# A change to a kernel

A Trainium2 kernel in raw Bass. Each change is traced through the code before it is run; then its result is given, and at the end why.

## The inputs

From the reference program:

~~~python
kernel_name = 'mk_pixart_seq_d4_seqx_r8_c75a26'
~~~

The reference program's inputs, by name, type and shape:

~~~text
x: float32 [16, 256, 128]
ctx_1024: float32 [16, 1601, 128]
cond_1024: float32 [16, 128]
L0_xcond_Wq: float32 [128, 128]
L0_xcond_bq: float32 [128]
L0_xcond_Wkv: float32 [128, 256]
L0_xcond_bkv: float32 [256]
L0_xcond_Wp: float32 [128, 128]
L0_xcond_bp: float32 [128]
L0_xcond_Wss_q: float32 [128, 256]
L0_xcond_bss_q: float32 [256]
L0_xcond_Wss_kv: float32 [128, 256]
L0_xcond_bss_kv: float32 [256]
L1_xcond_adaln_w: float32 [128, 768]
L1_xcond_adaln_b: float32 [768]
L1_xcond_qkv_w: float32 [128, 384]
L1_xcond_qkv_b: float32 [384]
L1_xcond_sa_proj_w: float32 [128, 128]
L1_xcond_sa_proj_b: float32 [128]
L1_xcond_q_w: float32 [128, 128]
L1_xcond_q_b: float32 [128]
L1_xcond_kv_w: float32 [128, 256]
L1_xcond_kv_b: float32 [256]
L1_xcond_ca_proj_w: float32 [128, 128]
L1_xcond_ca_proj_b: float32 [128]
L1_xcond_fc1_w: float32 [128, 512]
L1_xcond_fc1_b: float32 [512]
L1_xcond_fc2_w: float32 [512, 128]
L1_xcond_fc2_b: float32 [128]
L2_xcond_W_mod: float32 [128, 768]
L2_xcond_b_mod: float32 [768]
L2_xcond_W_qkv: float32 [128, 384]
L2_xcond_b_qkv: float32 [384]
L2_xcond_W_proj: float32 [128, 128]
L2_xcond_b_proj: float32 [128]
L2_xcond_W_qc: float32 [128, 128]
L2_xcond_b_qc: float32 [128]
L2_xcond_W_kvc: float32 [128, 256]
L2_xcond_b_kvc: float32 [256]
L2_xcond_W_cproj: float32 [128, 128]
L2_xcond_b_cproj: float32 [128]
L2_xcond_W_mlp1: float32 [128, 512]
L2_xcond_b_mlp1: float32 [512]
L2_xcond_W_mlp2: float32 [512, 128]
L2_xcond_b_mlp2: float32 [128]
L3_xcond_ln_gamma: float32 [128]
L3_xcond_ln_beta: float32 [128]
L3_xcond_Wq: float32 [128, 128]
L3_xcond_Wk: float32 [128, 128]
L3_xcond_Wv: float32 [128, 128]
L3_xcond_router_W: float32 [384, 3]
L3_xcond_router_b: float32 [3]
L3_xcond_e_w1: float32 [3, 384, 256]
L3_xcond_e_b1: float32 [3, 256]
L3_xcond_e_w2: float32 [3, 256, 128]
L3_xcond_e_b2: float32 [3, 128]
L3_xcond_gate_w1: float32 [384, 128]
L3_xcond_gate_b1: float32 [128]
L3_xcond_gate_w2: float32 [128, 128]
L3_xcond_gate_b2: float32 [128]
L3_xcond_out_w: float32 [128, 128]
L3_xcond_out_b: float32 [128]
~~~

## The kernel

This version passes the check below. Parts that the changes do not touch are left out, as marked.

~~~python
import numpy as np
import concourse.bass as bass
from concourse import mybir
from contextlib import ExitStack
B, N, D = 16, 256, 128
S = 1601
H, HD = 16, 8
G = 4
NG = H // G
R9 = 9 * HD
MR = 96
SCALE = float(HD) ** -0.5
# ... lines 13 to 15 left out
FULL = S // 128
# ... lines 17 to 19 left out
CROSS_TILES = [128] * FULL + [LAST]
# ... lines 21 to 26 left out
ATT = ["a0", "s1", "c1", "s2", "c2"]
# ... lines 28 to 32 left out
    cols, at = {}, 0
# ... lines 34 to 42 left out
    last, at3 = {}, 0
# ... lines 44 to 46 left out
        last[name] = (at3, n)
        at3 += n
    return cols, at, last, at3
COLS, NW, COLS3, NW3 = _columns()
# ... lines 51 to 61 left out
        self.name, self.before = name, before
# ... lines 63 to 117 left out
        self.ph, self.b, self.prev, self.nxt, self.misc = ph, b, prev, nxt, misc
# ... lines 119 to 141 left out
    last = B - 1
# ... lines 143 to 164 left out
class LastPhase:
    def __init__(self, start):
# ... lines 167 to 170 left out
        one = dict.fromkeys("""l_query l_shift l_shift_high l_shift_low l_rows l_rowed l_heads l_sum l_recip l_spread
            l_weighed l_ev l_evidence l_logits l_logit l_lmax l_lsub l_lexp l_lsum l_lrec l_prob""".split(), 1)
        nt = len(CROSS_TILES)
        one.update(l_max=2 * len(CHUNKS), l_maxed=2 * len(CHUNKS), l_scores=nt, l_probs=nt, l_pv=nt, l_acc=nt, l_pb=2,
                   l_pbc=2)
        self.c = Count({}, one, B)
        two = dict.fromkeys("""l_biases l_g2 l_tanh l_gate l_out l_delta l_stream""".split(), 1)
        two.update(l_hidden=7, l_silu=7, l_expert=3, l_w=3, l_routed=3)
# ... lines 179 to 191 left out
def build(nc, xT, ctxN, ctxT, wmod, wmain, w3, outT, phases):
# ... lines 193 to 198 left out
    plan = []
    for name in phases:
        before = plan[-1] if plan and isinstance(plan[-1], Phase) else None
        plan.append(Phase(name, start, before) if name in ATT else
                    MlpPhase(name, start) if name in MLP else LastPhase(start))
# ... lines 204 to 206 left out
    for k, ph in enumerate(plan):
# ... lines 208 to 210 left out
        ph.misc_after = misc
# ... lines 212 to 214 left out
    with ctx:
        def sb(name, shape, dt):
            return ctx.enter_context(nc.sbuf_tensor(name, shape, dt))
        sems = {}
        def sem(name):
            if name not in sems:
                sems[name] = ctx.enter_context(nc.semaphore(name))
            return sems[name]
# ... lines 223 to 225 left out
        X = sb("X", [D, B * N], f32)
        W = sb("W", [128, NW], f32)
        MODT = sb("MODT", [D, NMOD * B], f32)
        KP = [sb("KP%d" % g, [128, G * S], bf16) for g in range(NG)]
        QP = [sb("QP%d" % g, [128, G * N], bf16) for g in range(NG)]
        VA = [sb("VA%d" % k, [128, len(CROSS_TILES), G, HD + 1], f32) for k in range(2)]
        VN = sb("VN", [128, len(CROSS_TILES), D], f32)
        P = [sb("P%d" % k, [128, G * N], f32) for k in range(2)]
        CN = sb("CN", [128, len(CROSS_TILES), D], f32)
# ... lines 235 to 244 left out
        BPT = sb("BPT", [D, len(ATT)], f32)
# ... lines 246 to 254 left out
        CL = sb("CL", [128, len(CROSS_TILES)], f32)
# ... lines 256 to 264 left out
        bank = [ctx.enter_context(nc.psum_tensor("bank%d" % k, [128, 512], f32)) for k in range(8)]
        SC, OB, MB, MISC = bank[0:2], bank[2:4], bank[4:7], bank[7]
# ... lines 267 to 269 left out
        def w(name, k=0, n=None):
            at, width = COLS[name]
            return W[:, at + k:at + (width if n is None else k + n)]
# ... lines 273 to 276 left out
        def wait_apart(eng, name, n):
            eng.wait_ge(sem(name), n)
            eng.sem_inc(sem("passed"), 1)
# ... lines 280 to 283 left out
        def before(ph):
# ... lines 285 to 318 left out
        def mlp_tensor(pe, ph):
            at = ph.c.at
            stream_ready(pe, before(ph))
            with pe.Fori(0, B // 4) as q:
# ... lines 323 to 326 left out
                for k in range(2):
                    pe.wait_ge(sem("mlp_squared"), at("mlp_squared", q * 2, k + 1))
                    nc.tensor.matmul(bank[2 + k][:, :], w("mean"), SQS[k], start=True, stop=True).then_inc(
# ... lines 330 to 342 left out
        def mlp_scalar(act, ph):
            at = ph.c.at
            with act.Fori(0, B // 4) as q:
# ... lines 346 to 348 left out
                for k in range(2):
                    act.wait_ge(sem("mlp_var"), at("mlp_var", q * 2, k + 1))
                    nc.scalar.activation(LGS[k], bank[2 + k][:, :], ACT.Ln, bias=w("eps6")).then_inc(
# ... lines 352 to 355 left out
            with act.Fori(0, B // 2) as i:
                for c in range(4):
                    act.wait_ge(sem("mlp_hidden"), at("mlp_hidden", i, c + 1))
                    nc.scalar.activation(HM[c], bank[2 + c][:, :], ACT.Gelu_apprx_tanh,
                                         bias=w(ph.name + "b1", c, 1)).then_inc(sem("mlp_act"), 1)
            nc.scalar.preload_act_table_set(LN_EXP)
        def mlp_vector(dve, ph):
            at = ph.c.at
            with dve.Fori(0, B // 4) as q:
                for k in range(2):
                    dve.wait_ge(sem("mlp_mean"), at("mlp_mean", q * 2, k + 1))
                    nc.vector.tensor_tensor(XCS[k], X[:, ds(q * 4 * N + k * 2 * N, 2 * N)], bank[k][:, :],
                                            ALU.subtract).then_inc(sem("mlp_centered"), 1)
                for k in range(2):
# ... lines 370 to 372 left out
                    for r in range(2):
                        b = q * 4 + (2 * k + r)
                        last = nc.vector.tensor_scalar(XMA[:, ds(b * N, N)], XNS[k][:, r * N:(r + 1) * N],
                                                       modcol(ph.mod[0], b), modcol(ph.mod[1], b), ALU.mult, ALU.add)
                    last.then_inc(sem("mlp_normed"), 1)
                dve.wait_ge(sem("mlp_normed"), at("mlp_normed", q * 2, 2))
            with dve.Fori(0, B // 2) as i:
                dve.wait_ge(sem("mlp_out"), at("mlp_out", i, 1))
                for r in range(2):
                    last = nc.vector.tensor_scalar(XC[:, r * N:(r + 1) * N], bank[6][:, r * N:(r + 1) * N],
                                                   w(ph.name + "b2"), modcol(ph.gate, i * 2 + r), ALU.add, ALU.mult)
                last.then_inc(sem("mlp_gated"), 1)
                dve.wait_ge(sem("mlp_gated"), at("mlp_gated", i, 1))
                nc.vector.tensor_tensor(X[:, ds(i * 2 * N, 2 * N)], X[:, ds(i * 2 * N, 2 * N)], XC[:, :],
                                        ALU.add).then_inc(sem("stream_done"), 1)
# ... lines 388 to 390 left out
        def last_sync(sp, ph):
            at, at2 = ph.c.at, ph.c2.at
            def load(b, r):
                sp.dma_start(CTX_T[r][:, 0:S], ctxT[ds(b, 1)].rearrange("o d s -> (o d) s")).then_inc(
                    sem("l_ctxT%d" % r), 16)
                sp.dma_start(CTX_N[r][:, 0:FULL, :], ctxN[ds(b, 1), 0:FULL * 128, :].rearrange(
                    "o (t p) d -> (o p) t d", p=128)).then_inc(sem("l_ctx%d" % r), 16)
                sp.dma_start(CTX_N[r][0:LAST, FULL, :], ctxN[ds(b, 1), FULL * 128:S, :].rearrange(
                    "o p d -> (o p) d")).then_inc(sem("l_ctx%d" % r), 16)
            def store(i):
                sp.wait_ge(sem("l_stream"), at2("l_stream", i, 1))
                sp.dma_start(outT[:, ds(i * 2 * N, 2 * N)], X[:, ds(i * 2 * N, 2 * N)]).then_inc(
                    sem("out_stored"), 16)
            c2 = [p for p in plan if isinstance(p, Phase)][-1]
            stream_ready(sp, c2)
            for r in range(2):
                load(r, r)
            for r in range(2):
                sp.wait_ge(sem("l_pv"), at("l_pv", r, len(CROSS_TILES)))
                load(2 + r, r)
            with sp.Fori(1, B // 2 - 1) as i:
                for r in range(2):
                    sp.wait_ge(sem("l_pv"), at("l_pv", i * 2 + r, len(CROSS_TILES)))
# ... lines 414 to 417 left out
            sp.wait_ge(sem("out_stored"), 16 * (B // 2))
        def last_tensor(pe, ph):
            at, at2 = ph.c.at, ph.c2.at
            stream_ready(pe, before(ph))
            pe.wait_ge(sem("last_weights"), 32)
            for u in range(7):
                for_anchor = w3c("ew1", (2 * E3 + u // 2) * 2 * D + (u % 2) * D, D) if u < 6 else w3c("gw1", 2 * D, D)
                nc.tensor.matmul(bank[0][:, u * B:(u + 1) * B], for_anchor, COND, start=True, stop=True)
            for b in range(B):
                last = nc.tensor.matmul(bank[1][:, b * E3:(b + 1) * E3], COND[:, b:b + 1].to_broadcast([D, 128]),
# ... lines 428 to 430 left out
            def norms(q):
                at0 = ph.c0.at
                pe.wait_ge(sem("l_centered"), at0("l_centered", q * 2, 0))
                for k in range(2):
                    nc.tensor.matmul(bank[k][:, :], w("mean"), X[:, ds(q * 4 * N + k * 2 * N, 2 * N)], start=True,
                                     stop=True).then_inc(sem("l_mean"), 1)
                for name, after, first in (("l_var", "l_squared", 2), ("l_q", "l_normed", 4), ("l_k", "l_qf", 6)):
                    for k in range(2):
# ... lines 439 to 441 left out
                        nc.tensor.matmul(bank[first + k][:, :], lhsT, rhs, start=True, stop=True).then_inc(
# ... lines 443 to 459 left out
            def tail(b, r, t):
                if t == ph.tail["sum"]:
                    pe.wait_ge(sem("l_acc"), at("l_acc", b, len(CROSS_TILES)))
                    wait(pe, "l_pbc", at("l_pbc", b, 0))
                    for qt in range(2):
                        last = nc.tensor.matmul(MISC[:, qt:qt + 1], ACC[r][:, qt * 128:(qt + 1) * 128], w("one"),
# ... lines 466 to 499 left out
            def step(b, r, prev, ahead):
                kn, kT = CTX_N[r], CTX_T[r]
                for t in range(len(CROSS_TILES) + 1):
# ... lines 503 to 512 left out
                    if t:
# ... lines 514 to 517 left out
                        nc.tensor.matmul(OB[0][:, 0:N], kn[0:kt, t - 1, :], P[v % 2][0:kt, 0:N], start=(t == 1),
# ... lines 519 to 525 left out
            def experts(i):
# ... lines 527 to 529 left out
                for u in range(7):
                    for k, src in ((0, NX), (1, EV)):
                        wt = w3c("ew1", (k * E3 + u // 2) * 2 * D + (u % 2) * D, D) if u < 6 else w3c("gw1", k * D, D)
                        last = nc.tensor.matmul(bank[u][:, :], wt, src[:, :], start=(k == 0), stop=(k == 1))
                    last.then_inc(sem("l_hidden"), 1)
                for e in range(E3):
                    pe.wait_ge(sem("l_silu"), at2("l_silu", i, 2 * e + 2))
                    for k in range(2):
                        last = nc.tensor.matmul(bank[(7, 0, 1)[e]][:, :], w3c("ew2", (2 * e + k) * D, D), HID[2 * e + k],
# ... lines 539 to 541 left out
                nc.tensor.matmul(bank[3][:, :], w3c("gw2"), HID[6], start=True, stop=True).then_inc(sem("l_g2"), 1)
                pe.wait_ge(sem("l_routed"), at2("l_routed", i, 3))
                nc.tensor.matmul(bank[4][:, :], w3c("ow"), XN[:, :], start=True, stop=True).then_inc(sem("l_out"), 1)
# ... lines 545 to 554 left out
        def last_scalar(act, ph):
            at, at2 = ph.c.at, ph.c2.at
            def one(at, b, name, after, k, *args, **kw):
                act.wait_ge(sem(after), at(after, b, k))
                nc.scalar.activation(*args, **kw).then_inc(sem(name), 1)
            def norms(q):
                at0 = ph.c0.at
                for k in range(2):
                    one(at0, q * 2, "l_squared", "l_centered", k + 1, SQS[k], XCS[k], ACT.Square)
                for k in range(2):
                    one(at0, q * 2, "l_log", "l_var", k + 1, LGS[k], bank[2 + k][:, :], ACT.Ln, bias=w("eps5"))
                    one(at0, q * 2, "l_rstd", "l_log", k + 1, RSTDS[k], LGS[k], ACT.Exp, scale=-0.5)
                for k in range(2):
                    one(at0, q * 2, "l_qf", "l_q", k + 1, XMS[k], bank[4 + k][:, :], ACT.Copy)
            def row(b, r):
                one(at, b, "l_rowed", "l_rows", 1, ROW[r][:, :], MB[2][0:2, 0:N], ACT.Copy)
            def tail(b, r, t):
                half = slice(r * N, (r + 1) * N)
                if t == ph.tail["ev"]:
                    one(at, b, "l_evidence", "l_ev", 1, EV[:, half], MISC[:, 0:N], ACT.Copy)
                elif t == ph.tail["logits"]:
                    one(at, b, "l_lexp", "l_lsub", 1, LT[:, 2, :], LT[:, 1, :], ACT.Exp)
                elif t == ph.tail["pb0"]:
                    one(at, b, "l_pbc", "l_pb", 1, PB[:, 0:2, half], MISC[:, :].rearrange("p (e q) -> p e q", e=2),
                        ACT.Copy)
                elif t == ph.tail["pb1"]:
                    one(at, b, "l_pbc", "l_pb", 2, PB[:, 2, half], MISC[:, 0:N], ACT.Copy)
            def step(b, r, prev, ahead):
                for t, kt in enumerate(CROSS_TILES):
# ... lines 584 to 586 left out
                    one(at, b, "l_probs", "l_scores", t + 1, P[v % 2][0:kt, 0:N], SC[v % 2][0:kt, 0:N], ACT.Exp,
# ... lines 588 to 591 left out
                one(at, b, "l_heads", "l_pv", len(CROSS_TILES), OBS, OB[0][:, 0:N], ACT.Copy)
                if ahead:
                    row(b + 1, 1 - r)
            def experts(i):
                nc.scalar.preload_act_table(ACT.Silu)
                act.wait_ge(sem("l_biases"), at2("l_biases", i, 1))
                for u in range(7):
                    act.wait_ge(sem("l_hidden"), at2("l_hidden", i, u + 1))
                    for r in range(2):
                        last = nc.scalar.activation(HID[u][:, r * N:(r + 1) * N], bank[u][:, r * N:(r + 1) * N],
# ... lines 602 to 604 left out
                nc.scalar.activation(LG[:, :], bank[3][:, :], ACT.Tanh, bias=HGB[:, :], scale=0.5).then_inc(
# ... lines 606 to 614 left out
        def last_vector(dve, ph):
            at, at2 = ph.c.at, ph.c2.at
            dve.wait_ge(sem("l_anchor"), 1)
            nc.vector.tensor_tensor(EA[:, 0:6 * B].rearrange("p (u b) -> p u b", b=B),
                                    bank[0][:, 0:6 * B].rearrange("p (u b) -> p u b", b=B),
                                    w3c("eb1").unsqueeze(2).to_broadcast([D, 6, B]), ALU.add)
            nc.vector.tensor_scalar(EA[:, 6 * B:7 * B], bank[0][:, 6 * B:7 * B], w3c("gb1"), None, ALU.add)
            nc.vector.tensor_tensor(RA[:, :].rearrange("p (b e) -> p b e", e=E3),
                                    bank[1][:, 0:B * E3].rearrange("p (b e) -> p b e", e=E3),
                                    w3c("rb").unsqueeze(1).to_broadcast([D, B, E3]), ALU.add)
# ... lines 625 to 627 left out
            def norms(q):
                def after(name, k):
                    dve.wait_ge(sem(name), ph.c0.at(name, q * 2, k + 1))
                for k in range(2):
                    after("l_mean", k)
                    nc.vector.tensor_tensor(XCS[k], X[:, ds(q * 4 * N + k * 2 * N, 2 * N)], bank[k][:, :],
                                            ALU.subtract).then_inc(sem("l_centered"), 1)
                for k in range(2):
# ... lines 636 to 638 left out
                    nc.vector.tensor_scalar(XMA[:, ds(q * 4 * N + k * 2 * N, 2 * N)], XNS[k], w3c("gamma"),
                                            w3c("beta"), ALU.mult, ALU.add).then_inc(sem("l_normed"), 1)
                for k in range(2):
                    after("l_k", k)
                    nc.vector.tensor_scalar(QKA[:, ds(q * 4 * N + k * 2 * N, 2 * N)], bank[6 + k][:, :], 1.0, None,
# ... lines 644 to 649 left out
            def maximum(b, r, j):
                qt, c = j // len(CHUNKS), j % len(CHUNKS)
                after_b(b, "l_max", j + 1)
                nc.vector.tensor_reduce(MX[:, qt, c:c + 1], MB[j % 3][:, 0:CHUNKS[c][1]], AX.X, ALU.max).then_inc(
                    sem("l_maxed"), 1)
            def shifts(b, r):
                after_b(b, "l_maxed", 2 * len(CHUNKS))
                nc.vector.tensor_reduce(NMF[:, 0:2], MX[:, 0:2, :], AX.X, ALU.max, negate=True).then_inc(
# ... lines 658 to 663 left out
            def tail(b, r, t):
# ... lines 665 to 674 left out
                elif t == ph.tail["logits"]:
                    after("l_logits")
                    nc.vector.tensor_tensor(LT[:, 0, :].rearrange("p (t e) -> p t e", e=E3),
                                            MISC[:, 0:2 * E3].rearrange("p (t e) -> p t e", e=E3),
                                            RA[:, ds(b * E3, E3)].unsqueeze(1).to_broadcast([128, 2, E3]),
                                            ALU.add).then_inc(sem("l_logit"), 1)
                    after("l_logit")
                    nc.vector.tensor_reduce(LT[:, 3, 0:2], LT[:, 0, :].rearrange("p (t e) -> p t e", e=E3), AX.X,
# ... lines 683 to 688 left out
                elif t == ph.tail["logits"] + 1:
                    after("l_lexp")
                    nc.vector.tensor_reduce(LT[:, 3, 2:4], LT[:, 2, :].rearrange("p (t e) -> p t e", e=E3), AX.X,
                                            ALU.add).then_inc(sem("l_lsum"), 1)
# ... lines 693 to 699 left out
            def step(b, r, prev, ahead):
# ... lines 701 to 704 left out
                for t, kt in enumerate(CROSS_TILES):
# ... lines 706 to 709 left out
                    else:
                        after_b(b, "l_acc", t)
                        nc.vector.tensor_tensor(ACC[r][0:kt, :], ACC[r][0:kt, :], P[v % 2][0:kt, 0:N],
                                                ALU.add).then_inc(sem("l_acc"), 1)
# ... lines 714 to 719 left out
            def experts(i):
                nc.vector.tensor_scalar(EAP[:, :, :], EA[:, :].rearrange("p (u b) -> p u b", b=B)[:, :, ds(i * 2, 2)],
                                        1.0, None, ALU.mult).then_inc(sem("l_biases"), 1)
                for e in range(E3):
                    dve.wait_ge(sem("l_expert"), at2("l_expert", i, e + 1))
                    dst = XN if e == 0 else (XC, XM)[e - 1]
                    nc.vector.scalar_tensor_tensor(out=dst[:, :], in0=bank[(7, 0, 1)[e]][:, :], scalar=w3c("eb2", e, 1),
                                                   in1=PB[:, e, :], op0=ALU.add, op1=ALU.mult).then_inc(sem("l_w"), 1)
                dve.wait_ge(sem("l_w"), at2("l_w", i, 3))
                nc.vector.tensor_tensor(XC[:, :], XC[:, :], XM[:, :], ALU.add).then_inc(sem("l_routed"), 1)
                dve.wait_ge(sem("l_routed"), at2("l_routed", i, 1))
                nc.vector.tensor_tensor(XN[:, :], XN[:, :], XC[:, :], ALU.add).then_inc(sem("l_routed"), 2)
                dve.wait_ge(sem("l_tanh"), at2("l_tanh", i, 1))
                nc.vector.tensor_scalar(RSTD[:, :], LG[:, :], 0.5, 0.5, ALU.mult, ALU.add).then_inc(sem("l_gate"), 1)
                dve.wait_ge(sem("l_gate"), at2("l_gate", i, 1))
                dve.wait_ge(sem("l_out"), at2("l_out", i, 1))
                nc.vector.scalar_tensor_tensor(out=XC[:, :], in0=bank[4][:, :], scalar=w3c("ob"), in1=RSTD[:, :],
                                               op0=ALU.add, op1=ALU.mult).then_inc(sem("l_delta"), 1)
                dve.wait_ge(sem("l_delta"), at2("l_delta", i, 1))
                nc.vector.tensor_tensor(X[:, ds(i * 2 * N, 2 * N)], X[:, ds(i * 2 * N, 2 * N)], XC[:, :],
                                        ALU.add).then_inc(sem("l_stream"), 1)
# ... lines 741 to 748 left out
            ph.run(dve, step, experts)
            for t in range(len(CROSS_TILES)):
                tail(B - 1, 1, t)
            experts(B // 2 - 1)
        block = ctx.enter_context(nc.Block())
# ... lines 754 to 761 stand in the diff
                if ph.cross:
                    wait(sp, "misc_full", el.misc)
                    if ph.raw:
                        sp.dma_start(CT[:, 0:S], ctxT[ds(b, 1)].rearrange("o d s -> (o d) s")).then_inc(
                            sem("ctx_loaded"), 16)
                    else:
                        sp.dma_start(CN[:, 0:FULL, :], ctxN[ds(b, 1), 0:FULL * 128, :].rearrange(
# ... lines 769 to 774 stand in the diff
                sp.dma_start(scr_q.rearrange("a d h q -> (d h) a q"), QS[:, :, :]).then_inc(sem("split_stored"), 16)
                kscr = scr_k if ph.cross else scr_ks
                for made, k0, n in ph.key_stores:
                    sp.wait_ge(sem("low_done"), at("low_done", b, made))
                    sp.dma_start(kscr[:, :, k0:k0 + n].rearrange("(r d) h k -> (d h) r k", r=3),
                                 KS[:, :, k0:k0 + n]).then_inc(sem("split_stored"), 16)
# ... lines 781 to 786 stand in the diff
                    sp.dma_start(KP[g][0:R9, 0:G * ph.nk], kscr[:, G * g:G * g + G, :].rearrange(
                        "r h k -> r (h k)").unsqueeze(0).to_broadcast([3, 3 * HD, G * ph.nk])).then_inc(
                        sem("packed_loaded%d" % g), 16)
                    for a in range(3):
                        sp.dma_start(QP[g][24 * a:24 * a + 24, :], scr_q[a, :, G * g:G * g + G, :].rearrange(
                            "d h q -> d (h q)").unsqueeze(0).to_broadcast([3, HD, G * N])).then_inc(
                            sem("packed_loaded%d" % g), 16)
            sp.wait_ge(sem("cleared"), 1)
            for ph in plan:
                if isinstance(ph, Phase):
                    if ph.el["before"]:
                        prepare(ph.el["before"])
                    prepare(ph.el["first"])
                    with sp.Fori(1, B - 1) as i:
# ... lines 801 to 803 left out
                    if ph.name == "c2" and "l3" in phases:
                        stream_ready(sp, ph)
                        sp.dma_start(W3A, w3[:, 0:SPLIT3]).then_inc(sem("last_weights"), 16)
                        sp.dma_start(W3B, w3[:, SPLIT3:NW3]).then_inc(sem("last_weights"), 16)
                elif isinstance(ph, LastPhase):
                    last_sync(sp, ph)
            if not isinstance(plan[-1], LastPhase):
                stream_ready(sp, plan[-1])
                sp.dma_start(outT, X[:, :]).then_inc(sem("out_stored"), 16)
                sp.wait_ge(sem("out_stored"), 16)
        @block.tensor
        def _(pe):
            pe.wait_ge(sem("wmod_loaded"), 16)
            pe.wait_ge(sem("cond_done"), 1)
            for k in range(NMOD):
                last = nc.tensor.matmul(MISC[:, k * B:(k + 1) * B], WM[:, k * D:(k + 1) * D], CND[:, 2 * B:3 * B],
# ... lines 820 to 835 stand in the diff
                ph, b = el.owner(role)
                at, use = ph.c.at, el.use(role, name)
                wait(pe, "misc_free", use)
                if name == "mean":
                    if ph.before and ph.before.gate is not None:
                        pe.wait_ge(sem("stream_done"), ph.before.c.at("stream_done", b, 1))
# ... lines 842 to 851 left out
                elif name[0] == "t":
                    j = int(name[1])
                    pe.wait_ge(sem("ctx_normed"), at("ctx_normed", b, 1))
                    for k, t in enumerate(range(4 * j, min(4 * j + 4, ph.nt))):
                        last = nc.tensor.transpose(MISC[:, k * 128:(k + 1) * 128], CN[:, t, :], w("ident"))
# ... lines 857 to 861 left out
                elif name[0] == "v":
                    src = CT if ph.cross else XM
                    for k, t in enumerate(range(4 * int(name[1]), min(4 * int(name[1]) + 4, ph.nt))):
# ... lines 865 to 867 left out
                elif name == "d":
                    pe.wait_ge(sem("heads_copied"), at("heads_copied", b, NG))
                    for g in range(NG):
# ... lines 871 to 880 left out
                elif name == "y":
                    pe.wait_ge(sem("group_done"), at("group_done", b, NG))
                    for g in range(NG):
                        last = nc.tensor.matmul(MISC[:, 0:N], w(ph.name + "wp", g * D, D), ON[g][:, :],
                                                start=(g == 0), stop=(g == NG - 1))
                last.then_inc(sem("misc_full"), 1)
            def scores(ph, b, g, t, half):
# ... lines 888 to 891 left out
                for k in range(2):
                    h = 2 * half + k
                    c0 = h * ph.nk + t * 128
                    last = nc.tensor.matmul(SC[half][0:kt, k * N:(k + 1) * N], KP[g][:, c0:c0 + kt],
                                            QP[g][:, h * N:(h + 1) * N], start=True, stop=True)
                last.then_inc(sem("scores_full"), 1)
            def maximum(ph, b, g, j):
# ... lines 899 to 906 left out
                if ph.cross:
                    r, c = j // len(CHUNKS), j % len(CHUNKS)
                    h, qt, (c0, n) = r // 2, r % 2, CHUNKS[c]
                    last = nc.tensor.matmul(dst[:, 0:n], QP[g][0:MR, h * N + qt * 128:h * N + qt * 128 + 128],
                                            KP[g][0:MR, h * ph.nk + c0:h * ph.nk + c0 + n], start=True, stop=True)
                else:
                    for qt in range(2):
                        last = nc.tensor.matmul(dst[:, qt * N:(qt + 1) * N],
                                                QP[g][0:MR, j * N + qt * 128:j * N + qt * 128 + 128],
                                                KP[g][0:MR, j * ph.nk:(j + 1) * ph.nk], start=True, stop=True)
                last.then_inc(sem("max_full"), 1)
            def shift_rows(ph, b, g):
                pe.wait_ge(sem("shift_ready"), ph.c.at("shift_ready", b, g + 1))
                for half in range(2):
                    dst = MB[1 + half]
                    for r in range(4):
                        last = nc.tensor.matmul(dst[MR:MR + 2, r * 128:(r + 1) * 128], NMB[g % 2][:, 4 * half + r, :],
                                                IDB[:, :], start=True, stop=True)
                    last.then_inc(sem("rows_full"), 1)
            def head_values(ph, b, g, t):
# ... lines 927 to 931 left out
                for h in range(G):
                    last = nc.tensor.matmul(OB[g % 2][32 * h:32 * h + HD + 1, 0:N], VA[g % 2][0:kt, t, h, :],
# ... lines 934 to 936 left out
            def element(el):
                ph, b = el.ph, el.b
                last_tile = (el.prev[0], el.prev[1], NG - 1, el.prev[0].nt - 1) if el.prev else None
                for g in range(NG):
                    ahead = (ph, b, g + 1) if g + 1 < NG else (*el.nxt, 0) if el.nxt else None
# ... lines 942 to 959 left out
                            shift_rows(*ahead)
                        for piece_ in behind:
                            piece(el, *piece_)
            for ph in plan:
                if isinstance(ph, Phase):
                    if ph.el["before"]:
# ... lines 966 to 974 stand in the diff
                    element(ph.el["last"])
                    if ph.el["after"]:
                        head_values(ph, B - 1, NG - 1, ph.nt - 1)
                        for piece_ in sum(ph.el["after"].here(0), []):
                            piece(ph.el["after"], *piece_)
                elif isinstance(ph, MlpPhase):
                    mlp_tensor(pe, ph)
                else:
# ... lines 983 to 995 stand in the diff
                use = None if name in NO_BANK else el.use(role, name)
                if name == "square":
                    act.wait_ge(sem("misc_free"), el.use(role, "mean") + 1)
                    nc.scalar.activation(SQ[:, 0:N], XC[:, 0:N], ACT.Square).then_inc(sem("squared"), 1)
                elif name == "var":
                    act.wait_ge(sem("misc_full"), use + 1)
                    nc.scalar.activation(LG[:, 0:N], MISC[:, 0:N], ACT.Ln, bias=w(ph.eps)).then_inc(sem("misc_free"), 1)
                    act.wait_ge(sem("misc_free"), use + 1)
                    nc.scalar.activation(RSTD[:, 0:N], LG[:, 0:N], ACT.Exp, scale=-0.5).then_inc(sem("rstd_done"), 1)
                elif name == "ctx_scale":
                    act.wait_ge(sem("stats_done"), at("stats_done", b, 1))
                    nc.scalar.activation(CL[:, :], MV[:, :, 1], ACT.Ln, bias=w(ph.eps)).then_inc(sem("ctx_log"), 1)
                    act.wait_ge(sem("ctx_log"), at("ctx_log", b, 1))
                    nc.scalar.activation(CR[:, :], CL[:, :], ACT.Exp, scale=-0.5).then_inc(sem("ctx_rstd"), 1)
# ... lines 1010 to 1023 left out
                    last.then_inc(sem("misc_free"), 1)
# ... lines 1025 to 1033 left out
                    last.then_inc(sem("misc_free"), 1)
                elif name[0] == "v":
# ... lines 1036 to 1041 left out
                    nc.scalar.copy(VN[0:kt, t0:t0 + n, :],
                                   MISC[0:kt, 0:n * D].rearrange("p (t d) -> p t d", d=D)).then_inc(
                        sem("misc_free"), 1)
# ... lines 1045 to 1051 left out
            def copy_heads(ph, b, g):
                at = ph.c.at
                act.wait_ge(sem("pv_done"), at("pv_done", b, (g + 1) * ph.nt))
                wait(act, "group_done", at("group_done", b, g + 1 - NG))
                nc.scalar.copy(RS[g][:, :], OB[g % 2][:, 0:N]).then_inc(sem("heads_copied"), 1)
            def copy_rows(ph, b, g):
                for half in range(2):
                    act.wait_ge(sem("rows_full"), ph.c.at("rows_full", b, 2 * g + half + 1))
                    nc.scalar.copy(QP[g][MR:MR + 2, half * 2 * N:(half + 1) * 2 * N],
                                   MB[1 + half][MR:MR + 2, :]).then_inc(sem("rows_done"), 1)
            def element(el):
                ph, b = el.ph, el.b
                for g in range(NG):
                    ahead = (ph, b, g + 1) if g + 1 < NG else (*el.nxt, 0) if el.nxt else None
                    for t in range(ph.nt):
# ... lines 1067 to 1077 left out
                        elif t == (1 if ph.cross else 0) and el.prev:
                            copy_heads(*el.prev, NG - 1)
                        if ahead and t == ph.shift_tile:
                            copy_rows(*ahead)
                        for piece_ in behind:
                            piece(el, *piece_)
            for ph in plan:
                if isinstance(ph, Phase):
# ... lines 1086 to 1091 stand in the diff
                        element(ph.el["middle"](i))
                    element(ph.el["last"])
                    if ph.el["after"]:
                        copy_heads(ph, B - 1, NG - 1)
                elif isinstance(ph, MlpPhase):
                    mlp_scalar(act, ph)
                else:
# ... lines 1099 to 1118 stand in the diff
                dve.sem_inc(sem(name), 1)
            dve.wait_ge(sem("cond_exp"), 1)
            nc.vector.tensor_scalar_add(CND[:, B:2 * B], CND[:, 0:B], 1.0).then_inc(sem("cond_step"), 1)
            dve.wait_ge(sem("cond_step"), 1)
            nc.vector.reciprocal(CND[:, 0:B], CND[:, B:2 * B]).then_inc(sem("cond_step"), 1)
# ... lines 1124 to 1135 stand in the diff
                                    WM[:, NMOD * D:NMOD * (D + 1)].unsqueeze(2).to_broadcast([D, NMOD, B]),
                                    ALU.add).then_inc(sem("cond_step"), 1)
            dve.wait_ge(sem("cond_step"), 3)
            for k in MOD_SCALES:
                last = nc.vector.tensor_scalar_add(MODT[:, k * B:(k + 1) * B], MODT[:, k * B:(k + 1) * B], 1.0)
            last.then_inc(sem("mod_done"), 1)
            dve.wait_ge(sem("mod_done"), 1)
            dve.wait_ge(sem("x_loaded"), 16)
            def piece(el, role, name):
# ... lines 1145 to 1150 left out
                        sem("misc_free"), 1)
                elif name == "norm":
# ... lines 1153 to 1156 left out
                    if ph.mod:
                        dve.wait_ge(sem("unit_done"), at("unit_done", b, 1))
                        nc.vector.tensor_scalar(XM[:, 0:N], XN[:, 0:N], modcol(ph.mod[0], b), modcol(ph.mod[1], b),
                                                ALU.mult, ALU.add).then_inc(sem("normed"), 1)
                elif name[:5] == "stats":
# ... lines 1162 to 1164 left out
                    nc.vector.bn_stats(ST[:, t, :], CN[:, t, :]).then_inc(sem("stats_read"), 1)
                    wait_apart(dve, "stats_read", at("stats_read", b, t + 1))
                    last = nc.vector.bn_aggr(MV[:, t, :], ST[:, t, :])
                    if t == FULL:
# ... lines 1169 to 1180 left out
                    nc.vector.reciprocal(RDN[:, :], MISC[:, 0:2 * H]).then_inc(sem("misc_free"), 1)
                    dve.wait_ge(sem("misc_free"), use + 1)
# ... lines 1183 to 1185 left out
                elif name[0] == "e":
# ... lines 1187 to 1190 left out
                    last.then_inc(sem("misc_free"), 1)
                    dve.wait_ge(sem("misc_free"), use + 1)
                    dve.sem_inc(sem("group_done"), 2)
                elif name == "y":
                    bias = BPT[:, ph.layer:ph.layer + 1]
                    dve.wait_ge(sem("misc_full"), use + 1)
                    if ph.gate is None:
                        nc.vector.scalar_tensor_tensor(out=xcols(b), in0=MISC[:, 0:N], scalar=bias,
                                                       in1=xcols(b), op0=ALU.add, op1=ALU.add).then_inc(
                            sem("misc_free"), 1)
                    else:
                        nc.vector.tensor_scalar(XU[:, :], MISC[:, 0:N], bias, modcol(ph.gate, b),
                                                ALU.add, ALU.mult).then_inc(sem("misc_free"), 1)
                        dve.wait_ge(sem("misc_free"), use + 1)
                        nc.vector.tensor_tensor(xcols(b), xcols(b), XU[:, :], ALU.add).then_inc(
                            sem("stream_done"), 1)
            def maximum(ph, b, g, j):
# ... lines 1208 to 1210 left out
                if ph.cross:
                    r, c = j // len(CHUNKS), j % len(CHUNKS)
                    nc.vector.tensor_reduce(MX[:, r, c:c + 1], src[:, 0:CHUNKS[c][1]], AX.X, ALU.max).then_inc(
                        sem("max_done"), 1)
                else:
                    nc.vector.tensor_reduce(MX[:, 2 * j:2 * j + 2, 0], src[:, :].rearrange("p (t k) -> p t k", t=2),
                                            AX.X, ALU.max).then_inc(sem("max_done"), 1)
            def shifts(ph, b, g):
# ... lines 1219 to 1221 left out
                nc.vector.tensor_reduce(NMF[:, :], parts, AX.X, ALU.max, negate=True).then_inc(sem("shift_step"), 1)
# ... lines 1223 to 1227 left out
            def element(el):
                ph, b = el.ph, el.b
                for g in range(NG):
                    ahead = (ph, b, g + 1) if g + 1 < NG else (*el.nxt, 0) if el.nxt else None
# ... lines 1232 to 1246 left out
            for ph in plan:
                if isinstance(ph, Phase):
                    if ph.el["before"]:
                        for piece_ in sum(ph.el["before"].here(0), []):
                            piece(ph.el["before"], *piece_)
# ... lines 1252 to 1257 stand in the diff
                    element(ph.el["last"])
                    if ph.el["after"]:
                        for piece_ in sum(ph.el["after"].here(0), []):
                            piece(ph.el["after"], *piece_)
                elif isinstance(ph, MlpPhase):
                    mlp_vector(dve, ph)
                else:
# ... lines 1265 to 1270 stand in the diff
                    return
                ph, b = el.nxt
                at = ph.c.at
                if name == "ctx_norm":
                    wait_apart(pool, "ctx_offset", at("ctx_offset", b, 1))
                    for t in range(ph.nt):
                        last = nc.gpsimd.tensor_scalar(CN[:, t, :], CN[:, t, :], CR[:, t:t + 1], CO[:, t:t + 1],
                                                       ALU.mult, ALU.add)
                    last.then_inc(sem("ctx_normed"), 1)
                elif name == "q" or name[0] == "k":
# ... lines 1281 to 1286 left out
                    first = 0 if name == "q" else 1 + int(name[1])
                    pool.wait_ge(sem("misc_free"), el.use(role, name) + 1)
                    for k, (dst, c, n, r) in enumerate(units):
                        rest = REST[:, r:r + n]
                        nc.gpsimd.tensor_tensor(rest, rest, dst[:, 0, c:c + n], ALU.subtract).then_inc(
                            sem("rest_done"), 1)
                        wait_apart(pool, "rest_done", at("rest_done", b, first + k + 1))
                        nc.gpsimd.tensor_copy(dst[:, 1, c:c + n], rest).then_inc(sem("mid_done"), 1)
                        pool.wait_ge(sem("mid_done"), at("mid_done", b, first + k + 1))
                        nc.gpsimd.tensor_tensor(dst[:, 2, c:c + n], rest, dst[:, 1, c:c + n],
                                                ALU.subtract).then_inc(sem("low_done"), 1)
            def pack_values(prev, ph, b, g, el):
                at = ph.c.at
                if g == 0:
                    pool.wait_ge(sem("misc_free"), el.use("prep", "v3" if ph.cross else "v0") + 1)
# ... lines 1302 to 1305 left out
                else:
                    stream_ready(pool, before(ph))
                nc.gpsimd.tensor_copy(
                    VA[g % 2][:, 0:ph.nt, :, 0:HD],
                    VN[:, 0:ph.nt, G * HD * g:G * HD * (g + 1)].rearrange("p t (h d) -> p t h d", d=HD)).then_inc(
                    sem("values_packed"), 1)
            def element(el):
                ph, b = el.ph, el.b
                for g in range(NG):
                    for t in range(ph.nt):
                        for piece_ in sum(el.here(g * ph.nt + t), []):
                            piece(el, *piece_)
                        if g < NG - 1 and t == 1:
# ... lines 1319 to 1321 left out
            for ph in plan:
                if isinstance(ph, Phase):
                    if ph.el["before"]:
                        for piece_ in sum(ph.el["before"].here(0), []):
                            piece(ph.el["before"], *piece_)
                        pack_values(None, ph, 0, 0, ph.el["before"])
                    element(ph.el["first"])
# ... lines 1329 to 1331 left out
def lay_out(a):
# ... lines 1333 to 1339 left out
    def strips(m):
        p = np.zeros((4, 32, NG, m.shape[1]), f)
        p[:, :HD] = m.reshape(NG, 4, HD, -1).transpose(1, 2, 0, 3)
        return p.reshape(128, -1)
    k = np.arange(128)
    main = {"mean": np.full((D, D), 1.0 / D, f), "ident": np.eye(D, dtype=f),
            "pick": (k[:, None] == 32 * np.arange(G)[None, :] + HD).astype(f),
            "eps5": np.full((D, 1), 1e-5, f), "eps6": np.full((D, 1), 1e-6, f), "one": np.ones((D, 1), f)}
    def attention(n, wq, bq, wk, bk, wv, bv, wp, bp):
        main.update({n + "wq": dh(wq), n + "wk": dh(wk), n + "wv": wv, n + "wp": strips(wp), n + "bv": strips(bv[:, None]),
                     n + "bq": col(dh(bq)), n + "bk": col(dh(bk)), n + "bp": col(bp)})
    l0, l1, l2, l3 = ({k[len(p):]: v for k, v in a.items() if k.startswith(p)}
                      for p in ("L0_xcond_", "L1_xcond_", "L2_xcond_", "L3_xcond_"))
    attention("a0", l0["Wq"], l0["bq"], l0["Wkv"][:, :D], l0["bkv"][:D], l0["Wkv"][:, D:], l0["bkv"][D:], l0["Wp"],
              l0["bp"])
    for n, wqkv, bqkv, wp, bp in (("s1", l1["qkv_w"], l1["qkv_b"], l1["sa_proj_w"], l1["sa_proj_b"]),
                                  ("s2", l2["W_qkv"], l2["b_qkv"], l2["W_proj"], l2["b_proj"])):
        attention(n, wqkv[:, :D], bqkv[:D], wqkv[:, D:2 * D], bqkv[D:2 * D], wqkv[:, 2 * D:], bqkv[2 * D:], wp, bp)
    for n, wq, bq, wkv, bkv, wp, bp in (
            ("c1", l1["q_w"], l1["q_b"], l1["kv_w"], l1["kv_b"], l1["ca_proj_w"], l1["ca_proj_b"]),
            ("c2", l2["W_qc"], l2["b_qc"], l2["W_kvc"], l2["b_kvc"], l2["W_cproj"], l2["b_cproj"])):
        attention(n, wq, bq, wkv[:, :D], bkv[:D], wkv[:, D:], bkv[D:], wp, bp)
# ... lines 1362 to 1366 left out
    last = {"wq": l3["Wq"], "wkT": l3["Wk"].T, "wv": l3["Wv"],
            "rw": l3["router_W"].reshape(3, D, E3).transpose(1, 0, 2),
            "ew1": l3["e_w1"].reshape((E3,) + thirds + (2, D)).transpose(2, 1, 0, 3, 4),
            "ew2": l3["e_w2"].reshape(E3, 2, D, D).transpose(2, 0, 1, 3),
            "gw1": l3["gate_w1"].reshape(thirds + (D,)).transpose(1, 0, 2), "gw2": l3["gate_w2"],
            "ow": l3["out_w"], "gamma": col(l3["ln_gamma"]), "beta": col(l3["ln_beta"]), "rb": row(l3["router_b"]),
# ... lines 1373 to 1376 left out
    return {
# ... lines 1378 to 1381 left out
        "w_main": np.concatenate([main[n].reshape(D, -1) for n in COLS], axis=1),
# ... lines 1383 to 1397 left out
~~~

## The check

Each version is built for the chip and then run in the instruction-level simulator with its race detector on. The run must end, and the outputs must be finite and agree with the reference within bounds. A version can fail by a data race, a semaphore race, a deadlock, NaN or inf, wrong values, a read of memory that it has not written, or a refusal by the build. The simulator fills memory that was never written with NaN and refuses most reads of bytes that still belong to an earlier tile.

## Change 1, to the kernel above

~~~diff
--- before.py
+++ after.py
@@ -754,8 +754,9 @@
         @block.sync
         def _(sp):
             sp.dma_start(WM[:, :], wmod).then_inc(sem("wmod_loaded"), 16)
-            sp.dma_start(W[:, :], wmain).then_inc(sem("weights_loaded"), 16)
-            sp.dma_start(X[:, :], xT).then_inc(sem("x_loaded"), 16)
+            first = COLS["s1wq"][0]
+            sp.dma_start(W[:, 0:first], wmain[:, 0:first]).then_inc(sem("weights_loaded"), 16)
+            sp.dma_start(X[:, 0:2 * N], xT[:, 0:2 * N]).then_inc(sem("x_loaded"), 16)
             def prepare(el):
                 ph, b = el.nxt
                 at = ph.c.at
@@ -769,6 +770,9 @@
                             "o (p t) d -> (o p) t d", t=FULL)).then_inc(sem("ctx_loaded"), 16)
                         sp.dma_start(CN[0:LAST, FULL, :], ctxN[ds(b, 1), FULL * 128:S, :].rearrange(
                             "o p d -> (o p) d")).then_inc(sem("ctx_loaded"), 16)
+                if el is plan[0].el["before"]:
+                    sp.dma_start(X[:, 2 * N:B * N], xT[:, 2 * N:B * N]).then_inc(sem("rest_loaded"), 16)
+                    sp.dma_start(W[:, first:NW], wmain[:, first:NW]).then_inc(sem("rest_loaded"), 16)
                 for g in range(NG):
                     wait(sp, "packed_loaded%d" % g, at("packed_loaded%d" % g, b, 0))
                 sp.wait_ge(sem("low_done"), at("low_done", b, 1))
@@ -781,6 +785,7 @@
                 sp.wait_ge(sem("split_stored"), at("split_stored", b, ph.c.per["split_stored"]))
                 for g in range(NG):
                     if el.ph is None:
+                        sp.wait_ge(sem("packs_set"), 2)
                         stream_ready(sp, before(ph))
                     else:
                         sp.wait_ge(sem("scores_full"), el.ph.c.at("scores_full", el.b, 2 * el.ph.nt * (g + 1)))
@@ -820,16 +825,9 @@
                                         start=True, stop=True)
             last.then_inc(sem("mod_full"), 1)
             pe.wait_ge(sem("weights_loaded"), 16)
-            for k, a in enumerate(ATT):
-                for g in range(NG):
-                    last = nc.tensor.matmul(bank[0][:, k:k + 1], w(a + "wp", g * D, D), w(a + "bv", g, 1),
-                                            start=(g == 0), stop=(g == NG - 1))
-            last.then_inc(sem("bias_full"), 1)
-            pe.wait_ge(sem("bias_done"), 1)
             pe.wait_ge(sem("x_loaded"), 16)
             pe.wait_ge(sem("mod_done"), 1)
             pe.wait_ge(sem("cleared"), 1)
-            pe.wait_ge(sem("ones_set"), 1)
             def piece(el, role, name):
                 if name in NO_BANK:
                     return
@@ -966,9 +964,18 @@
                         stream_ready(pe, before(ph))
                         for piece_ in sum(ph.el["before"].here(0), []):
                             piece(ph.el["before"], *piece_)
+                        pe.wait_ge(sem("packs_set"), 2)
                         for j in range(ph.nm):
                             maximum(ph, 0, 0, j)
                         shift_rows(ph, 0, 0)
+                    if ph is plan[0]:
+                        pe.wait_ge(sem("rest_loaded"), 32)
+                        for k, a in enumerate(ATT):
+                            for g in range(NG):
+                                last = nc.tensor.matmul(bank[0][:, k:k + 1], w(a + "wp", g * D, D),
+                                                        w(a + "bv", g, 1), start=(g == 0), stop=(g == NG - 1))
+                        last.then_inc(sem("bias_full"), 1)
+                        pe.wait_ge(sem("bias_done"), 1)
                     element(ph.el["first"])
                     with pe.Fori(1, B - 1) as i:
                         element(ph.el["middle"](i))
@@ -983,13 +990,11 @@
                     last_tensor(pe, ph)
         @block.scalar
         def _(act):
-            act.wait_ge(sem("weights_loaded"), 16)
             nc.scalar.preload_act_table_set(LN_EXP)
-            nc.scalar.activation(CL[:, 0:1], w("one"), ACT.Ln).then_inc(sem("act_ready"), 1)
             act.wait_ge(sem("wmod_loaded"), 16)
             nc.scalar.activation(CND[:, 0:B], WM[:, NMOD * (D + 1):NWM], ACT.Exp, scale=-1.0).then_inc(
                 sem("cond_exp"), 1)
-            act.wait_ge(sem("ones_set"), 1)
+            act.wait_ge(sem("weights_loaded"), 16)
             def piece(el, role, name):
                 ph, b = el.owner(role)
                 at = ph.c.at
@@ -1086,6 +1091,7 @@
                     if ph.el["before"]:
                         for piece_ in sum(ph.el["before"].here(0), []):
                             piece(ph.el["before"], *piece_)
+                        act.wait_ge(sem("packs_set"), 2)
                         copy_rows(ph, 0, 0)
                     element(ph.el["first"])
                     with act.Fori(1, B - 1) as i:
@@ -1099,20 +1105,13 @@
                     last_scalar(act, ph)
         @block.vector
         def _(dve):
-            nc.vector.memset(CN[:, :, :], 0.0)
+            nc.vector.memset(CN[:, FULL, :], 0.0)
             for k in range(2):
                 nc.vector.memset(VA[k][:, :, :, :], 1.0)
-            nc.vector.memset(VN[:, :, :], 0.0)
+            nc.vector.memset(VN[:, FULL, :], 0.0)
             for k in range(2):
-                nc.vector.memset(OB[k][:, :], 0.0)
-            for g in range(NG):
-                nc.vector.memset(QP[g][:, :], 0.0)
-                last = nc.vector.memset(KP[g][:, :], 0.0)
+                last = nc.vector.memset(OB[k][:, :], 0.0)
             last.then_inc(sem("cleared"), 1)
-            dve.wait_ge(sem("cleared"), 1)
-            for g in range(NG):
-                last = nc.vector.memset(KP[g][MR:MR + 2, :], 1.0)
-            last.then_inc(sem("ones_set"), 1)
             for name in ("probs_full", "pv_done", "heads_copied"):
                 dve.sem_inc(sem(name), 2)
             for name in ("mlp_centered", "mlp_gated", "l_centered"):
@@ -1124,12 +1123,11 @@
             dve.wait_ge(sem("cond_step"), 2)
             nc.vector.tensor_tensor(CND[:, 2 * B:3 * B], CND[:, 0:B], WM[:, NMOD * (D + 1):NWM], ALU.mult).then_inc(
                 sem("cond_done"), 1)
+            nc.vector.memset(KP[0][:, :], 0.0).then_inc(sem("keys_cleared"), 1)
+            dve.wait_ge(sem("keys_cleared"), 1)
+            nc.vector.memset(KP[0][MR:MR + 2, :], 1.0).then_inc(sem("packs_set"), 1)
             dve.wait_ge(sem("weights_loaded"), 16)
             nc.vector.tensor_copy(IDB[:, :], w("ident"))
-            dve.wait_ge(sem("bias_full"), 1)
-            for k, a in enumerate(ATT):
-                last = nc.vector.tensor_tensor(BPT[:, k:k + 1], bank[0][:, k:k + 1], w(a + "bp"), ALU.add)
-            last.then_inc(sem("bias_done"), 1)
             dve.wait_ge(sem("mod_full"), 1)
             nc.vector.tensor_tensor(MODT[:, :].rearrange("p (k b) -> p k b", b=B),
                                     MISC[:, 0:NMOD * B].rearrange("p (k b) -> p k b", b=B),
@@ -1252,6 +1250,12 @@
                         for j in range(ph.nm):
                             maximum(ph, 0, 0, j)
                         shifts(ph, 0, 0)
+                    if ph is plan[0]:
+                        dve.wait_ge(sem("bias_full"), 1)
+                        for k, a in enumerate(ATT):
+                            last = nc.vector.tensor_tensor(BPT[:, k:k + 1], bank[0][:, k:k + 1], w(a + "bp"), ALU.add)
+                        last.then_inc(sem("bias_done"), 1)
+                        dve.wait_ge(sem("bias_done"), 1)
                     element(ph.el["first"])
                     with dve.Fori(1, B - 1) as i:
                         element(ph.el["middle"](i))
@@ -1265,6 +1269,17 @@
                     last_vector(dve, ph)
         @block.gpsimd
         def _(pool):
+            for g in range(NG):
+                last = nc.gpsimd.memset(QP[g][:, :], 0.0)
+                if g:
+                    last = nc.gpsimd.memset(KP[g][:, :], 0.0)
+            last.then_inc(sem("packs_cleared"), 1)
+            pool.wait_ge(sem("packs_cleared"), 1)
+            for g in range(1, NG):
+                last = nc.gpsimd.memset(KP[g][MR:MR + 2, :], 1.0)
+            last.then_inc(sem("ones_set"), 1)
+            pool.wait_ge(sem("ones_set"), 1)
+            pool.sem_inc(sem("packs_set"), 1)
             pool.wait_ge(sem("cleared"), 1)
             def piece(el, role, name):
                 if role != "prep":
~~~

### Trace

**Step 1. The hunks in order.**
- Sync start: the `W` and `X` loads shrink to `W[:, 0:first]` (`first = COLS["s1wq"][0]`) and `X[:, 0:2*N]`; semaphores `weights_loaded`, `x_loaded`.
- `prepare`: for the first phase's `before` element, two DMAs bring the rest of `X` and `W`, each +16 on `rest_loaded`.
- `prepare`: a wait `packs_set >= 2` when `el.ph is None`.
- Tensor: the bias matmuls into `bank[0]` and the `ones_set` wait leave the start.
- Tensor, plan loop: `packs_set` wait before `maximum`; wait `rest_loaded >= 32`, bias matmuls and `bias_done` wait before `element(first)`.
- Scalar: the warm-up `Ln` into `CL` with `act_ready` goes; `weights_loaded` moves down; `packs_set` replaces `ones_set` before `copy_rows`.
- Vector: `CN` and `VN` are cleared only in tile `FULL`; `QP` and `KP` clears leave; `KP[0]` is cleared and its ones set later; the `BPT` adds move before `element(first)`.
- Pool: clears all `QP` and `KP[1..3]`, sets ones in `KP[1..3]`, increments `packs_set`.

**Step 2. Split loads and their counts.** `X[:, 0:512]` and `X[:, 512:4096]` are disjoint and cover 16*256 columns. `W[:, 0:first]` and `W[:, first:NW]` cover `NW`. Two DMAs share `rest_loaded`, yet the only wait is for 32, the full sum, so no partial count from one can stand in for the other. `first` is a local of the sync function read by the nested `prepare`; the printed lines do not rebind it.

**Step 3. Is any late column of `X` read early?** The `before` element prepares b=0, columns 0:256. `element(first)` prepares b=1 (256:512), and the loop's first trip, i=1, prepares b=2, which is late data. The tensor engine has passed `rest_loaded >= 32` before `element(first)`. The vector engine passes `bias_full`, whose increment sits on a matmul queued behind that wait. So it may touch `xcols(2)` and, on the last trip, `xcols(15)`. The scalar engine's later inputs arrive through `misc_full` and `scores_full` produced after that wait. No early read of `X` is found.

**Step 4. Is any late column of `W` read early?** The `before` pieces read `w("mean")`, `w(ph.eps)`, the a0 projections and biases, and `IDB` copies `w("ident")`. These must lie below `COLS["s1wq"][0]`. The body of `_columns` is left out. `lay_out` lists mean, ident, pick, eps5, eps6, one, then a0, then s1, and `np.concatenate([... for n in COLS])` follows `COLS` itself, so that listing suggests an order but does not prove it. This remains a residual risk.

The moved bias code reads `wp`, `bv` of all five attentions on the tensor engine after `rest_loaded`, and `bp` on the vector engine after `bias_full`. Both are covered. MLP and later scalar reads of `w(...)` follow matmuls issued after the wait.

**Step 5. `KP` and `QP` initialisation.** Pool runs g=0: `QP[0]`; g=1..3: `QP[g]`, `KP[g]`. The increment is on `KP[3]`. Each Q7 core serves its own partitions in sequence, and an instruction completes only when all cores have finished (the Trainium skill, GPSIMD Engine Reference), so the earlier memsets are finished too. `packs_cleared >= 1` then orders the ones at partitions 96:98. `ones_set >= 1` orders those before `pool.sem_inc(sem("packs_set"), 1)`.

Vector clears `KP[0]`, waits `keys_cleared`, writes ones, and its completion gives the other +1. Total is exactly 2 and every wait asks for 2, so either order of arrival is harmless and neither can satisfy it alone. All eight buffers are cleared: `KP[0]` by vector, `KP[1..3]` and `QP[0..3]` by Pool. Pool memset of bf16 in SBUF is an ordinary operation, and partition 96 is a quadrant start.

**Step 6. Users of those buffers.** Sync writes `KP[g][0:72]` and `QP[g][0:72]` by DMA. For the first fill, `sp.wait_ge(sem("packs_set"), 2)` stands before them; later fills follow in queue order. Tensor's `maximum` reads rows 0:96, including zeros in 72:96, behind the same wait. Its scores read all 128 rows in `element(first)`, later still. Scalar's `copy_rows` writes `QP[g][96:98]`, ordered after Pool's clear by its own `packs_set` wait. Rows 98:127 stay zero in both.

**Step 7. Narrower clears of `CN` and `VN`.** FULL = 1601//128 = 12 and LAST = 65. `CN[:, 0:12, :]` is wholly written by the DMA of 1536 rows; rows 65:127 of tile 12 are not, and `memset(CN[:, FULL, :])` covers them for `bn_stats(ST, CN[:, t, :])`. `VN[0:kt, t0:t0+n, :]` fills tiles 0..11 on 128 rows and tile 12 on 65; the memset fills the rest, which `pack_values` reads. In a self phase two full tiles are enough.

Sync passes `cleared` before `prepare`. Scalar does not wait on it directly: does its `VN` write race the memset? It waits for `misc_full`, from a tensor engine that passed `pe.wait_ge(sem("cleared"), 1)`. That chain holds. Pool's `VA` writes come after its own `cleared` wait, and `OB` memsets now carry the increment as last of the block. If hidden views alias these buffers, the printed lines do not show it.

**Step 8. Bias in `bank[0]` and the wait cycle.** `bank[0]` is `SC[0]`. `shift_rows` uses `MB[1]`, `MB[2]`; the destination in `maximum` is left out, but `shifts` follows all reads of the maxima and `shift_rows` waits `shift_ready`. Tensor writes five columns, each a closed group of four matmuls. Vector reads after `bias_full`, and tensor waits `bias_done` before any score overwrites the bank. Vector also waits `bias_done`, so `BPT` is ready for its `y` pieces.

Can it deadlock? Sync issues the rest loads before waiting for `low_done`, so they depend on nothing later. Vector performs maxima and `shifts` before `bias_full`; tensor needs `shift_ready` before the bias, then `rest_loaded`. The chain runs one way. At the start, tensor needs `mod_done`; vector reaches it through `mod_full`, already incremented, and no longer through `bias_full`.

**Step 9. Removed scalar instruction.** `act_ready` has no wait in any printed line. The start sections of all engines are shown whole around it. `CL[:, 0:1]` was a scratch target; `ctx_scale` writes the whole of `CL` first. The `Exp` on `CND` still waits `wmod_loaded`. `IDB` is written before `mod_done`, ahead of its first use.

**Step 10. Weighing.** The riskiest new access is the early use of `W`, whose safety depends on the unprinted column order; the `lay_out` order favours it. Next is the first DMA into `KP` and `QP`, closed by `sp.wait_ge(sem("packs_set"), 2)`. The late `X` columns are closed by `pe.wait_ge(sem("rest_loaded"), 32)` with `bias_full`. No printed line leads to a failure, so the forecast is a pass; were it wrong, a read of unloaded weights would be the likeliest cause.

Verdict before the run: it passes the check (chance of passing: 82 in 100).

### Result

The version passed the check.

## Why change 1 passed

A near version failed with a data race:

~~~text
RaceCondition: Serialization hazard (Pool instruction with Q7 core 0 writing SBUF partitions 96-111 then Pool instruction with Q7 core 6 writing SBUF partitions 96-111): the earlier instruction is Pool instruction #14 and engine Pool is only synchronized with Pool instructions through #11 when the current instruction issues; two Q7 cores both reading, or both writing, the same 16 SBUF partitions at the same time can corrupt data and hang the Pool engine (seen on trn2 hardware). Make the Pool engine wait for the earlier instruction's completion before it issues the current one.
Earlier instruction:
[cut]
~~~

From that version to this one:

~~~diff
--- before.py
+++ after.py
@@ -1278,5 +1278,7 @@
             for g in range(1, NG):
                 last = nc.gpsimd.memset(KP[g][MR:MR + 2, :], 1.0)
-            last.then_inc(sem("packs_set"), 1)
+            last.then_inc(sem("ones_set"), 1)
+            pool.wait_ge(sem("ones_set"), 1)
+            pool.sem_inc(sem("packs_set"), 1)
             pool.wait_ge(sem("cleared"), 1)
             def piece(el, role, name):
~~~

The weak place is Pool's own start. `nc.gpsimd.memset(KP[g][MR:MR + 2, :], 1.0)` begins at partition 96, and the Q7 cores are counted from an operand's start partition, so core 0 writes partitions 96-111's block. A full-height Pool instruction starting at 0 uses core 6 there. The deciding rule comes from the message: two cores writing the same 16 partitions need a completion wait between the instructions. The skill page on Pool dispatch supports it, since consecutive Pool instructions are no barrier between cores.

Both changes of height are covered. `pool.wait_ge(sem("packs_cleared"), 1)` separates the clears from the ones, and `pool.wait_ge(sem("ones_set"), 1)` separates the ones from later full-height work.

The near version put the increment straight on `packs_set` and had no Pool wait after it. `pool.wait_ge(sem("cleared"), 1)` concerns only vector's memsets. The message says Pool was synchronized through #11 while #14, a core 0 write, was still open. #14 is likely the last ones memset, and the later instruction likely the first full-height Pool write in `piece`, because the message text shown names neither. In the kernel before the change, vector wrote these ones, so no Q7 core took part.

The trace in hindsight. The forecast was right. Step 5 decided it for Pool: it followed both waits and quoted that `ones_set >= 1` orders the ones before the `packs_set` increment. It treated the wait only as a guard for other engines and never asked which core serves partitions 96:98, or what Pool's next full-height write needs, so the real risk was closed without being seen. Step 4 rested on the left-out body of `_columns`; the pass settles that no early weight read occurs in the simulator. Steps 7 and 8 left possible aliases and the destination in `maximum` unprinted; the pass showed no fault there. Nothing here was run on a chip.

To carry over. When a memset starting at a partition other than 0 moves to Pool, check that Pool itself waits for its completion before the next Pool instruction that covers the same partitions from another start, even if other engines already wait on it.
